# A change to a kernel

A Trainium2 kernel in Tile. Each change is traced through the code before it is run; then its result is given, and at the end why.

## The reference

~~~python
import numpy as np
import jax
import jax.numpy as jnp
def _softmax(x, axis=-1):
    return jax.nn.softmax(x, axis=axis)
def _gelu(x):
    return jax.nn.gelu(x, approximate=True)
def _silu(x):
    return jax.nn.silu(x)
def _sigmoid(x):
    return jax.nn.sigmoid(x)
def _layernorm(x, axis=-1, eps=1e-05):
    m = jnp.mean(x, axis=axis, keepdims=True)
    v = jnp.var(x, axis=axis, keepdims=True)
    return (x - m) / jnp.sqrt(v + eps)
def _scatter_add(tgt, idx, src, axis=0):
    return tgt.at[idx].add(src)
def _segment_sum(src, seg, n):
    return jax.ops.segment_sum(src, seg, n)
kernel_name = 'mk_cond_resid_d1_seqx_r4_d36b50'
def setup_inputs(seed: int=0):
    np.random.seed(seed)
    _w = jnp.asarray
    def _rec_inputs():
        import jax
        import jax.numpy as jnp
        _rk = jax.random.key(seed)
        x = -0.0005207 + 1.001 * jax.random.normal(jax.random.fold_in(_rk, 1), (8, 512, 256), jnp.float32)
        _lenS = 512 - jax.random.randint(jax.random.fold_in(_rk, 7), (8,), 0, max(1, 512 // 4) + 1, jnp.int32)
        _lenS2 = 512 - jax.random.randint(jax.random.fold_in(_rk, 8), (8,), 0, max(1, 512 // 4) + 1, jnp.int32)
        fside_Bx8_0 = jax.random.uniform(jax.random.fold_in(_rk, 11), (8, 8), jnp.float32, 0.0, 0.556406)
        condB_sharedgateprob = jax.random.uniform(jax.random.fold_in(_rk, 12), (8,), jnp.float32, 0.0, 0.794948)
        return (x, fside_Bx8_0, condB_sharedgateprob)
    x, fside_Bx8_0, condB_sharedgateprob = _rec_inputs()
    def _L0_cond_setup():
        import jax, jax.numpy as jnp
        import numpy as np
        E, B, S, D, F = (8, 2, 256, 256, 1024)
        key = jax.random.key(seed)
        ks = jax.random.split(key, 9)
        sc_d = 1.0 / np.sqrt(D)
        sc_f = 1.0 / np.sqrt(F)
        hidden_states = jax.random.normal(ks[0], (B, S, D), dtype=jnp.float32)
        gating_probs = jax.nn.softmax(jax.random.normal(ks[1], (B, E), dtype=jnp.float32), axis=-1)
        shared_gate_prob = jax.nn.sigmoid(jax.random.normal(ks[2], (B, 1), dtype=jnp.float32))
        Wg = jax.random.normal(ks[3], (E, D, F), dtype=jnp.float32) * sc_d
        Wu = jax.random.normal(ks[4], (E, D, F), dtype=jnp.float32) * sc_d
        Wd = jax.random.normal(ks[5], (E, F, D), dtype=jnp.float32) * sc_f
        Sg = jax.random.normal(ks[6], (D, F), dtype=jnp.float32) * sc_d
        Su = jax.random.normal(ks[7], (D, F), dtype=jnp.float32) * sc_d
        Sd = jax.random.normal(ks[8], (F, D), dtype=jnp.float32) * sc_f
        return {'hidden_states': hidden_states, 'gating_probs': gating_probs, 'shared_gate_prob': shared_gate_prob, 'Wg': Wg, 'Wu': Wu, 'Wd': Wd, 'Sg': Sg, 'Su': Su, 'Sd': Sd}
    _L0_cond_all = _L0_cond_setup()
    _L0_cond_in = {k: v for k, v in _L0_cond_all.items() if k in ('Wg', 'Wu', 'Wd', 'Sg', 'Su', 'Sd')}
    del _L0_cond_all
    return {'x': x, 'fside_Bx8_0': fside_Bx8_0, 'condB_sharedgateprob': condB_sharedgateprob, 'L0_cond_Wg': _L0_cond_in['Wg'], 'L0_cond_Wu': _L0_cond_in['Wu'], 'L0_cond_Wd': _L0_cond_in['Wd'], 'L0_cond_Sg': _L0_cond_in['Sg'], 'L0_cond_Su': _L0_cond_in['Su'], 'L0_cond_Sd': _L0_cond_in['Sd']}
def reference(x, fside_Bx8_0, condB_sharedgateprob, L0_cond_Wg, L0_cond_Wu, L0_cond_Wd, L0_cond_Sg, L0_cond_Su, L0_cond_Sd):
    import jax
    import jax.numpy as jnp
    def _L0_cond_ref(hidden_states, gating_probs, shared_gate_prob, Wg, Wu, Wd, Sg, Su, Sd):
        import jax, jax.numpy as jnp
        import numpy as np
        E, B, S, D, F = (8, 2, 256, 256, 1024)
        h = hidden_states
        g = jnp.einsum('bsd,edf->ebsf', h, Wg)
        u = jnp.einsum('bsd,edf->ebsf', h, Wu)
        expert_outs = jnp.einsum('ebsf,efd->ebsd', jax.nn.silu(g) * u, Wd)
        expert_output = jnp.einsum('be,ebsd->bsd', gating_probs, expert_outs)
        shared = jnp.einsum('bsf,fd->bsd', jax.nn.silu(h @ Sg) * (h @ Su), Sd)
        sg = shared_gate_prob[:, :, None]
        return (1.0 - sg) * expert_output + sg * shared
    x = x + _L0_cond_ref(x, fside_Bx8_0, condB_sharedgateprob[:, None], L0_cond_Wg, L0_cond_Wu, L0_cond_Wd, L0_cond_Sg, L0_cond_Su, L0_cond_Sd)
    return x
~~~

## The kernel

This version passes the check below.

~~~python
from contextlib import ExitStack
import concourse.bass as bass
import concourse.tile as tile
from concourse import mybir
from concourse.bass import ts
from concourse.masks import make_identity
from concourse._compat import with_exitstack
F32 = mybir.dt.float32
AF = mybir.ActivationFunctionType
ALU = mybir.AluOpType
PSUM = bass.MemoryType.PSUM
@with_exitstack
def kernel_body(
    ctx: ExitStack,
    tc: tile.TileContext,
    x: bass.AP,
    gates: bass.AP,
    shared_gate: bass.AP,
    Wg: bass.AP,
    Wu: bass.AP,
    Wd: bass.AP,
    Sg: bass.AP,
    Su: bass.AP,
    Sd: bass.AP,
    out: bass.AP,
):
    nc = tc.nc
    B, S, D = x.shape
    E, _, F = Wg.shape
    P = 128
    NT = S // P
    NE = E + 1
    NI = 4
    GRP = F // (NI * P)
    NH = B // NI
    CI = (0.0, 1.0, -1.0, 2.0)
    PAIRS = ((1, 0), (0, 2), (3, 0), (1, 2), (3, 1), (3, 2))
    STARRED = 3
    OWN = (0, 1, 2, 3)
    const = ctx.enter_context(tc.tile_pool(name="const", bufs=1))
    wpool = ctx.enter_context(tc.tile_pool(name="w", bufs=5))
    atpool = ctx.enter_context(tc.tile_pool(name="at", bufs=3))
    upool = ctx.enter_context(tc.tile_pool(name="u", bufs=3))
    xpool = ctx.enter_context(tc.tile_pool(name="xp", bufs=4))
    vpool = ctx.enter_context(tc.tile_pool(name="v", bufs=3))
    bpool = ctx.enter_context(tc.tile_pool(name="b", bufs=2))
    ppool = ctx.enter_context(tc.tile_pool(name="p", bufs=6))
    ddpool = ctx.enter_context(tc.tile_pool(name="dd", bufs=8))
    hpool = ctx.enter_context(tc.tile_pool(name="h", bufs=11))
    sumpool = ctx.enter_context(tc.tile_pool(name="sum", bufs=8))
    tpool = ctx.enter_context(tc.tile_pool(name="t", bufs=2))
    apool = ctx.enter_context(tc.tile_pool(name="ap", bufs=1))
    zpool = ctx.enter_context(tc.tile_pool(name="z", bufs=6))
    spool = ctx.enter_context(tc.tile_pool(name="s", bufs=4))
    dpool = ctx.enter_context(tc.tile_pool(name="d", bufs=2))
    iopool = ctx.enter_context(tc.tile_pool(name="io", bufs=2))
    dram = ctx.enter_context(
        tc.tile_pool(name="dram", bufs=1, space=bass.MemoryType.DRAM)
    )
    ps_g = ctx.enter_context(tc.tile_pool(name="ps_g", bufs=3, space=PSUM))
    ps_o = ctx.enter_context(tc.tile_pool(name="ps_o", bufs=1, space=PSUM))
    ident = const.tile([P, P], F32, name="ident")
    make_identity(nc, ident)
    gp = nc.gpsimd
    ve = nc.vector
    paced = [False]
    def behind_in_order(ins, name):
        tc.add_manual_dep(
            ins.ins, name,
            mybir.DependencyInfo(
                mybir.DependencyClass.NoSync, mybir.DependencyReason.DATA
            ),
        )
    def transfer(to, at):
        ins = nc.sync.dma_start(to, at)
        if paced[0]:
            traced = reversed(nc.cur_bb.bb.instructions)
            product = next(i for i in traced if i.engine == mybir.EngineType.PE)
            behind_in_order(ins, product.name)
    def weights(e):
        return (Wg[e], Wu[e], Wd[e]) if e < E else (Sg, Su, Sd)
    coef = const.tile([P, NE, B], F32, name="coef")
    gt = const.tile([P, B, E], F32, name="gt")
    sgt = const.tile([P, B], F32, name="sgt")
    def load_gates():
        nc.scalar.dma_start(
            gt.rearrange("p b e -> p (b e)"),
            gates.rearrange("b e -> (b e)").partition_broadcast(P),
        )
        nc.scalar.dma_start(sgt, shared_gate.partition_broadcast(P))
    def make_coef():
        rest = const.tile([P, B], F32, name="rest")
        gp.tensor_scalar(rest, sgt, -1.0, 1.0, ALU.mult, ALU.add)
        for e in range(E):
            gp.tensor_tensor(coef[:, e, :], gt[:, :, e], rest, ALU.mult)
        gp.tensor_copy(coef[:, E, :], sgt)
    scratch = {}
    back = {}
    xhub = {}
    xdram = {}
    turned = [False, False]
    po_next = [0]
    held = [False, False]
    def new_po(name, turns=False):
        k = po_next[0]
        if held[k]:
            k = 1 - k
        if not turns:
            po_next[0] = 1 - k
        return ps_o.tile([P, S], F32, tag=f"po{k}", name=name), k
    def turn(bank, blocks):
        for t, block in enumerate(blocks):
            nc.tensor.transpose(bank[:, ts(t, P)], block, ident)
    def load_rows(pool, tag, b):
        rows = []
        for c in range(2):
            if pool is not iopool:
                t = pool.tile([P, 2, D], F32, tag=tag, name=f"xin{b}_{c}")
            elif c == 0:
                both = pool.tile([P, NT, D], F32, tag=tag, name=f"xin{b}")
            if pool is iopool:
                t = both[:, 2 * c : 2 * c + 2]
            transfer(
                t, x[b].rearrange("(p t) d -> p t d", t=NT)[:, 2 * c : 2 * c + 2, :]
            )
            rows.append(t)
        return rows
    def squares(a, b, q):
        return a[b].rearrange("s (k q d) -> q s k d", k=2, d=32)[q]
    waiting = []
    def next_square():
        if waiting:
            transfer(*waiting.pop(0))
    def all_squares():
        while waiting:
            next_square()
    def load_turned(to, b):
        at = x[b].rearrange("(c r t) d -> r t c d", r=32, t=NT)
        for k in (1, 0):
            for q in range(4):
                waiting.append((
                    to[k][ts(q, 32)].rearrange("r (t c d) -> r t c d", t=NT, d=32),
                    at[:, :, :, ts(4 * k + q, 32)],
                ))
    def first_products(u, rows):
        xt = xhub[0, 0] = xpool.tile([P, 2, S], F32, tag="x", name="x0_0")
        banks = []
        for k in range(2):
            pt, n = new_po(f"ptx0_0_{k}")
            turned[n] = True
            banks.append(pt)
        for m in range(2):
            u.bank[0, 0, m] = new_bank(u, m, "c00")
        def half(t, c):
            return t.rearrange("d (l t h) -> d l t h", l=4, h=32)[:, :, 2 * c : 2 * c + 2]
        def bring(c, k):
            at = banks[k].rearrange("d (l t h) -> d t h l", l=4, h=32)
            for t in range(2):
                nc.tensor.transpose(at[:, 2 * c + t], rows[c][:, t, ts(k, P)], ident)
            (nc.scalar.copy if k else ve.tensor_copy)(half(xt[:, k], c), half(banks[k], c))
        def product(c, m):
            nc.tensor.matmul(
                half(u.bank[0, 0, m], c), u.raw[0][:, m, 0], half(xt[:, 0], c),
                start=c == 0, stop=True, skip_group_check=True,
            )
        bring(0, 0)
        bring(0, 1)
        product(0, 0)
        bring(1, 0)
        product(0, 1)
        bring(1, 1)
        product(1, 0)
        product(1, 1)
    def turn_x(h, rows):
        for i in range(1, NI):
            xt = xpool.tile([P, 2, S], F32, tag="x", name=f"x{h}_{i}")
            for n_, k in enumerate((1, 0)):
                pt, n = new_po(f"ptx{h}_{i}_{k}")
                at = pt.rearrange("d (l t h) -> d t h l", l=4, h=32)
                for t in range(NT):
                    nc.tensor.transpose(at[:, t], rows[i][t // 2][:, t % 2, ts(k, P)], ident)
                turned[n] = True
                if k == 1:
                    nc.scalar.copy(xt[:, 1], pt)
                else:
                    ve.scalar_tensor_tensor(
                        xt[:, 0], xt[:, 1], -CI[i], pt, ALU.mult, ALU.add
                    )
                if n_ == 1:
                    xhub[h, i] = xt
                yield
    def prepare(h):
        def tile_of(name):
            return iopool.tile([P, 2, S], F32, tag="io", name=f"{name}{h}")
        for i in range(NI):
            to = xdram[h, i] = dram.tile([P, 2, S], F32, tag=f"xd{h}_{i}", name=f"xd{h}_{i}")
            rows = [
                zpool.tile([P, S], F32, tag="z", name=f"xin{i}_{k}_{h}") for k in range(2)
            ]
            load_turned(rows, NI * h + i)
            yield
            yield
            all_squares()
            both = tile_of(f"xt{i}_")
            for k in (1, 0):
                ve.transpose(both[:, k], rows[k])
                if k == 0 and CI[i] != 0.0:
                    ve.scalar_tensor_tensor(
                        both[:, 0], both[:, 1], -CI[i], both[:, 0], ALU.mult, ALU.add
                    )
                yield
            yield
            for k in (1, 0):
                transfer(to[:, k], both[:, k])
            yield
        for p, (i, j) in enumerate(PAIRS):
            d = CI[i] - CI[j]
            to = dram.tile([P, 3, S], F32, tag=f"xs{h}_{p}", name=f"xs{h}_{p}")
            at = {}
            for n in (i, j):
                at[n] = tile_of(f"f{p}_{n}_")
                transfer(at[n], xdram[h, n])
            yield
            yield
            v, B_i, B_j = at[i][:, 0], at[i][:, 1], at[j][:, 1]
            gp.tensor_tensor(v, v, at[j][:, 0], ALU.subtract)
            yield
            for B_n in (B_j, B_i):
                if d != 1.0:
                    gp.tensor_scalar(B_n, B_n, d, 0.0, ALU.mult, ALU.add)
                gp.tensor_tensor(B_n, v, B_n, ALU.add)
                yield
            yield
            yield
            for k, made in enumerate((v, B_j, B_i)):
                transfer(to[:, k], made)
            scratch[h, p] = to
            yield
    def load_x(h, i):
        xhub[h, i] = xpool.tile([P, 2, S], F32, tag="x", name=f"x{h}_{i}")
        transfer(xhub[h, i], xdram[h, i])
    def x_difference(u, p):
        i, j = PAIRS[p]
        v = vpool.tile([P, S], F32, tag="v", name=f"v{u.name}_{p}")
        if (u.h, p) not in scratch:
            ins = ve.tensor_sub(v, xhub[u.h, i][:, 0], xhub[u.h, j][:, 0])
            if p >= 2:
                behind_in_order(ins, u.latest.ins.name)
        else:
            transfer(v, scratch[u.h, p][:, 0])
        u.V[p] = v
    def x_sums(u, p):
        i, j = PAIRS[p]
        v = u.V[p]
        b = bpool.tile([P, 2, S], F32, tag="b", name=f"b{u.name}_{p}")
        if (u.h, p) not in scratch:
            d = CI[i] - CI[j]
            B_i, B_j = xhub[u.h, i][:, 1], xhub[u.h, j][:, 1]
            if d == 1.0:
                made = [ve.tensor_add(b[:, 0], v, B_j)]
                gp.tensor_tensor(b[:, 1], v, B_i, ALU.add)
            else:
                made = [
                    ve.scalar_tensor_tensor(b[:, k], B_n, d, v, ALU.mult, ALU.add)
                    for k, B_n in enumerate((B_j, B_i))
                ]
            for ins in made if p else ():
                behind_in_order(ins, u.latest.ins.name)
            scratch[u.h, p] = dram.tile(
                [P, 3, S], F32, tag=f"xs{u.h}_{p}", name=f"xs{u.h}_{p}"
            )
            u.store.append((scratch[u.h, p], v, b))
        else:
            transfer(b, scratch[u.h, p][:, 1:3])
        u.VB[p] = b
    def store_forms(u):
        for to, v, b in u.store:
            transfer(to[:, 0], v)
            transfer(to[:, 1:3], b)
        u.store = []
    def touch_banks():
        banks = [
            pool.tile([P, S], F32, tag=tag, name=f"touch{tag}{k}")
            for pool, tag, n in ((ps_g, "g0", 3), (ps_g, "g1", 3), (ps_o, "po0", 1), (ps_o, "po1", 1))
            for k in range(n)
        ]
        zero = zpool.tile([P, 2 * S], mybir.dt.bfloat16, tag="z", name="zero")[:, :S]
        ve.memset(zero, 0.0)
        warm = const.tile([P, 1], F32, name="warm")
        nc.scalar.activation(warm, ident[:, 0:1], AF.Silu)
        for bank in banks:
            nc.tensor.matmul(bank, zero[:, 0:P], zero, start=True, stop=True)
    class Unit:
        pass
    units = []
    for h in range(NH):
        for e in range(NE):
            for g in range(GRP):
                u = Unit()
                u.n, u.h, u.e, u.g = len(units), h, e, g
                u.opens = e == 0 and g == 0
                u.closes = e == NE - 1 and g == GRP - 1
                u.name = f"{h}_{e}_{g}"
                u.raw, u.at, u.U, u.W, u.V, u.VB = {}, {}, {}, {}, {}, {}
                u.Ps, u.Ds, u.f, u.bank, u.h_ = {}, {}, {}, {}, {}
                u.sg, u.rows, u.cols, u.X, u.store = {}, {}, {}, {}, []
                u.sums = []
                u.ad, u.Ud, u.Wd, u.form = {}, {}, {}, {}
                units.append(u)
    def load_w(u, i, queue=transfer):
        if i not in u.raw:
            u.raw[i] = wpool.tile([P, 2, 2, P], F32, tag="w", name=f"w{u.name}_{i}")
        t = u.raw[i]
        known = (u.e, u.g, "at", i) in forms
        for m in range(2):
            block = weights(u.e)[m][:, ts(NI * u.g + i, P)]
            if known:
                queue(t[:, m, 0], block[0:P])
            else:
                queue(t[:, m], block.rearrange("(k p) f -> p k f", p=P))
        if known:
            queue(t[:, :, 1], forms[u.e, u.g, "at", i])
    forms = {}
    def keep_form(u, name, p, tile_):
        if u.h:
            return
        at = dram.tile(
            list(tile_.shape), F32, tag=f"f{name}{u.name}{p}", name=f"f{name}{u.name}_{p}"
        )
        forms[u.e, u.g, name, p] = at
        lag = 10 if name in ("ad", "Ud") else 4
        made.append((clock[0] + lag, at, tile_))
        made.sort(key=lambda m: m[0])
    made = []
    clock = [0]
    def store_made():
        clock[0] += 1
        while made and made[0][0] <= clock[0]:
            _, to, tile_ = made.pop(0)
            transfer(to, tile_)
    def known_form(u, name, p, tile_):
        if u.h == 0 or (u.e, u.g, name, p) not in forms:
            return False
        transfer(tile_, forms[u.e, u.g, name, p])
        return True
    def make_at(u, i):
        raw = u.raw[i]
        if CI[i] == 0.0 or u.h:
            u.at[i] = raw[:, :, 1]
            return
        t = atpool.tile([P, 2, P], F32, tag="at", name=f"at{u.name}_{i}")
        at_of(t, CI[i], raw[:, :, 0], raw[:, :, 1])
        u.at[i] = t
        keep_form(u, "at", i, t)
    def at_of(t, c, a, A):
        if c == -1.0:
            gp.tensor_tensor(t, A, a, ALU.subtract)
        else:
            gp.tensor_tensor(t, a, A, ALU.add)
            if c == 2.0:
                gp.tensor_tensor(t, t, a, ALU.add)
    def scale(U, d):
        if d != 1.0:
            gp.tensor_scalar(U, U, 1.0 / d, 0.0, ALU.mult, ALU.add)
    def w_difference(u, p):
        i, j = PAIRS[p]
        U = upool.tile([P, 2, P], F32, tag="u", name=f"u{u.name}_{p}")
        u.U[p] = U
        if not known_form(u, "U", p, U):
            gp.tensor_tensor(U, u.at[i], u.at[j], ALU.subtract)
            scale(U, CI[i] - CI[j])
            keep_form(u, "U", p, U)
    def w_sums(u, p):
        i, j = PAIRS[p]
        W = bpool.tile([P, 2, 2, P], F32, tag="wb", name=f"wb{u.name}_{p}", bufs=3)
        u.W[p] = W
        if known_form(u, "W", p, W):
            return
        gp.tensor_tensor(W[:, 0], u.U[p], u.raw[i][:, :, 0], ALU.subtract)
        gp.tensor_tensor(W[:, 1], u.raw[j][:, :, 0], u.U[p], ALU.subtract)
        keep_form(u, "W", p, W)
    def load_d(u):
        t = dpool.tile([P, NI, D], F32, tag="wd", name=f"wd{u.name}")
        r0 = NI * u.g * P
        transfer(
            t, weights(u.e)[2][r0 : r0 + NI * P].rearrange("(c p) d -> p c d", p=P)
        )
        u.raw_d = t
    def make_ad(u):
        a, A = u.raw_d[:, :, 0:P], u.raw_d[:, :, P : 2 * P]
        t = dpool.tile([P, NI - 1, P], F32, tag="ad", name=f"ad{u.name}")
        known = known_form(u, "ad", 0, t)
        for i in range(NI):
            u.ad[i] = A[:, i]
            if CI[i] != 0.0:
                u.ad[i] = t[:, i - 1]
                if not known:
                    at_of(u.ad[i], CI[i], a[:, i], A[:, i])
        if known:
            return
        keep_form(u, "ad", 0, t)
    def d_difference(u, p):
        i, j = PAIRS[p]
        lo, hi = min(i, j), max(i, j)
        made = u.form[p] = upool.tile(
            [P, 3, P], F32, tag="ud", name=f"ud{u.name}_{p}", bufs=6
        )
        u.Ud[p] = made[:, 0]
        u.Wd[p] = {lo: made[:, 1], hi: made[:, 2]}
        if known_form(u, "Ud", p, made):
            return
        gp.tensor_tensor(u.Ud[p], u.ad[i], u.ad[j], ALU.subtract)
        scale(u.Ud[p], CI[i] - CI[j])
    def d_sums(u, p):
        if u.h and (u.e, u.g, "Ud", p) in forms:
            return
        i, j = PAIRS[p]
        lo, hi = min(i, j), max(i, j)
        gp.tensor_tensor(
            u.form[p][:, 1:3],
            u.Ud[p].unsqueeze(1).to_broadcast([P, 2, P]),
            u.raw_d[:, lo : hi + 1 : hi - lo, 0:P],
            ALU.subtract,
        )
        keep_form(u, "Ud", p, u.form[p])
    def new_bank(u, m, name, spare=False):
        if spare and u.n == 0:
            turned[m] = False
            return ps_o.tile([P, S], F32, tag=f"po{m}", name=f"{name}{m}_{u.name}")
        return ps_g.tile([P, S], F32, tag=f"g{m}", name=f"{name}{m}_{u.name}")
    def finish(u, m, i, j, bank):
        if m == 0:
            s = spool.tile([P, S], F32, tag="sg", name=f"sg{i}{j}_{u.name}")
            nc.scalar.activation(s, bank, AF.Silu)
            u.sg[i, j] = s
        else:
            b = NI * u.h + j
            t = hpool.tile([P, S], F32, tag="h", name=f"h{i}{j}_{u.name}")
            u.latest = ve.scalar_tensor_tensor(
                t, u.sg[i, j], coef[:, u.e, b : b + 1], bank, ALU.mult, ALU.mult
            )
            u.h_[i, j] = t
    def P_step(u, i, m):
        if (i, i, m) not in u.bank:
            bank = u.bank[i, i, m] = new_bank(u, m, f"c{i}{i}", i == 3)
            nc.tensor.matmul(
                bank, u.raw[i][:, m, 0], xhub[u.h, i][:, 0], start=True, stop=True
            )
        bank = u.bank[i, i, m]
        if i < 3:
            t = ppool.tile([P, S], F32, tag="p", name=f"P{i}{m}_{u.name}")
            nc.scalar.copy(t, bank)
            u.Ps[i, m] = t
        for p, (k, j) in enumerate(PAIRS):
            if max(k, j) == i:
                o = u.Ps[min(k, j), m]
                t = o
                if i < 3:
                    t = zpool.tile([P, S], F32, tag="z", name=f"f{k}{j}{m}_{u.name}")
                if k == i:
                    ve.tensor_sub(t, o, bank)
                else:
                    ve.tensor_sub(t, bank, o)
                u.f[p, m] = t
    def Q_step(u, i, m):
        bank = u.bank[i, i, m]
        nc.tensor.matmul(
            bank, u.at[i][:, m], xhub[u.h, i][:, 1],
            start=False, stop=True, skip_group_check=True,
        )
        t = ddpool.tile([P, S], F32, tag="dd", name=f"D{i}{m}_{u.name}")
        u.Ds[i, m] = t
        if u.n == 0 and m == 1:
            nc.scalar.copy(t, bank)
        finish(u, m, i, i, bank)
        if u.n or m == 0:
            nc.scalar.copy(t, bank)
    def seed(u, p, ms=(0, 1)):
        i, j = PAIRS[p]
        for m in ms:
            u.bank[j, i, m] = new_bank(u, m, f"c{j}{i}")
            nc.scalar.copy(u.bank[j, i, m], u.f[p, m])
    def R1_step(u, p, m):
        i, j = PAIRS[p]
        bank = u.bank[j, i, m]
        nc.tensor.matmul(
            bank, u.U[p][:, m], u.V[p], start=False, stop=True, skip_group_check=True
        )
        other = new_bank(u, m, f"c{i}{j}")
        u.bank[i, j, m] = other
        u.latest = ve.tensor_sub(other, u.Ds[j, m], bank)
    def R_step(u, p, m, r):
        i, j = PAIRS[p] if r == 0 else PAIRS[p][::-1]
        bank = u.bank[i, j, m]
        nc.tensor.matmul(
            bank, u.W[p][:, r, m], u.VB[p][:, r],
            start=False, stop=True, skip_group_check=True,
        )
        if r == 1:
            u.latest = ve.tensor_add(bank, bank, u.Ds[j, m])
        finish(u, m, i, j, bank)
    def h_sums(u, p):
        i, j = PAIRS[p]
        if not starred(u, p):
            return
        u.X[p] = tpool.tile([P, S], F32, tag="t", name=f"X{p}_{u.name}")
        ve.tensor_sub(u.X[p], u.h_[j, i], u.h_[i, j])
        for k, l in ((i, j), (j, i)):
            for which, n in (("rows", k), ("cols", l)):
                u.sums.append((which, n, (k, l)))
    def add_sum(u):
        which, n, at = u.sums.pop(0)
        sums = getattr(u, which)
        first = n not in sums
        if first:
            sums[n] = sumpool.tile([P, S], F32, tag="sum", name=f"{which}{n}_{u.name}")
        gp.tensor_tensor(sums[n], u.h_[n, n] if first else sums[n], u.h_[at], ALU.add)
    def flush_sums(u, which, n):
        while any(w == which and k == n for w, k, _ in u.sums):
            add_sum(u)
    def starred(u, p):
        return u.n + 1 < len(units) or p < STARRED
    def closes(u, p):
        return ending(u) and starred(u, p) or u.n + 2 == len(units) and p >= STARRED
    def ending(u):
        return u.closes and u.h + 1 == NH
    kept = {}
    tied = {}
    def keep(u, acc, *keys):
        for key in keys:
            if key in acc:
                kept[key] = dram.tile(
                    [P, S], F32, tag=f"kept{key[0]}{key[1]}", name=f"kept{key[0]}{key[1]}"
                )
                transfer(kept[key], acc[key])
    def down(u, acc):
        opened = u.closes and u.h + 1 < NH
        def tile_of(key):
            acc[key] = apool.tile(
                [P, S], F32, tag=f"acc{key[0]}{key[1]}", name=f"acc{key[0]}{key[1]}_{u.h}"
            )
            return acc[key]
        def put(key, bank, s):
            if key not in acc:
                if s == 1.0:
                    nc.scalar.copy(tile_of(key), bank)
                else:
                    nc.scalar.mul(tile_of(key), bank, s)
            elif s == 1.0:
                ve.tensor_add(acc[key], bank, acc[key])
            elif s == -1.0:
                ve.tensor_sub(acc[key], acc[key], bank)
            else:
                ve.scalar_tensor_tensor(acc[key], bank, s, acc[key], ALU.mult, ALU.add)
        def seeded(key, w, b):
            po, k = new_po(f"{key[0]}{key[1]}_{u.name}")
            full = key in acc and not turned[k]
            turned[k] = False
            if full:
                nc.scalar.copy(po, acc[key])
            nc.tensor.matmul(
                po, w, b, start=not full, stop=True, skip_group_check=full
            )
            return po, full
        def carried(key, w, b):
            po, full = seeded(key, w, b)
            if full:
                nc.scalar.copy(acc[key], po)
            else:
                put(key, po, 1.0)
            return po if full else acc[key]
        def single(key, w, b):
            po, k = new_po(f"{key[0]}{key[1]}_{u.name}")
            turned[k] = False
            nc.tensor.matmul(po, w, b, start=True, stop=True)
            return po, k
        late = []
        def close_late():
            while late:
                p, i, j, d = late.pop(0)
                V = acc["V", p]
                if d == 1.0:
                    gp.tensor_tensor(acc["b", i], acc["b", i], V, ALU.add)
                    gp.tensor_tensor(acc["b", j], acc["b", j], V, ALU.subtract)
                else:
                    put(("b", i), V, 1.0)
                    put(("b", j), V, -1.0)
        def pair(p):
            i, j = PAIRS[p]
            d = CI[i] - CI[j]
            A, k = single(("r", p), u.Wd[p][i], u.h_[i, j])
            put(("B", j), A, d)
            held[k] = True
            close_late()
            yield
            args = u.Wd[p][j], u.h_[j, i]
            if p in OWN and not closes(u, p):
                carried(("S", p), *args)
            else:
                if p in OWN:
                    o, full = seeded(("S", p), *args)
                    if not full:
                        ve.tensor_add(o, o, acc["S", p])
                else:
                    o, _ = single(("s", p), *args)
                put(("B", i), o, -d)
                put(("V", p), o, -1.0)
            yield
            nc.tensor.matmul(
                A, u.Ud[p], u.X[p], start=False, stop=True, skip_group_check=True
            )
            put(("V", p), A, 1.0)
            if closes(u, p):
                late.append((p, i, j, d))
            held[k] = False
            po_next[0] = 1 - k
            if opened:
                keep(u, acc, ("V", p), ("S", p))
            yield
        if u.n == 0:
            order = (0, 1, 2, 3, 4, 5, "p0", "q0", "q1", "p1", "q2", "p2", "q3", "p3")
        elif u.n + 1 < len(units):
            order = (0, 1, 2, 3, 4, "p0", "q0", 5, "q1", "p1", "q2", "p2", "q3", "p3")
        else:
            order = (0, 1, 2, "q1", "q2", "p1", "q0", "p2", "p0", "q3", "p3")
        done = {}
        for what in order:
            if isinstance(what, int):
                yield from pair(what)
                continue
            close_late()
            i = int(what[1])
            if what[0] == "p":
                flush_sums(u, "rows", i)
                done[what] = carried(("b", i), u.raw_d[:, i, 0:P], u.rows[i])
            else:
                flush_sums(u, "cols", i)
                po, _ = single(("q", i), u.ad[i], u.cols[i])
                put(("B", i), po, 1.0)
                done[what] = po
            if opened:
                keep(u, acc, ("b" if what[0] == "p" else "B", i))
            if ending(u) and f"p{i}" in done and f"q{i}" in done:
                if CI[i] != 0.0:
                    put(("B", i), done[f"p{i}"], -CI[i])
                    tied["closing"] = nc.cur_bb.bb.instructions[-1].name
                for r in (0, 1):
                    ends[u.h, i, r] = acc["bB"[r], i]
            yield
    def load_back(h, i):
        if (h, i) not in back:
            xr = iopool.tile([P, S // 32, 2, 32], F32, tag="io", name=f"xr{h}_{i}")
            for q in range(4):
                waiting.append((xr[ts(q, 32)], squares(x, NI * h + i, q)))
            back[h, i] = xr
        return back[h, i]
    def turn_back(h, i, r):
        b = NI * h + i
        block = ends.pop((h, i, r))
        pt, n = new_po(f"pto{b}_{r}")
        turned[n] = True
        turn(pt, [block[:, ts(t, P)] for t in range(NT)])
        pt = pt.rearrange("p (t d) -> p t d", t=NT)
        for c, xr in enumerate(last_rows[i]):
            part = xr[:, :, ts(r, P)]
            ins = ve.tensor_add(part, pt[:, 2 * c : 2 * c + 2], part)
            behind_in_order(ins, tied["closing"])
    def close_rows(h):
        def pair_of(name):
            return iopool.tile([P, 2, S], F32, tag="io", name=f"{name}_{h}")
        for i in range(NI):
            y = pair_of(f"y{i}")
            for r in range(2):
                transfer(y[:, r], kept["bB"[r], i])
            yield
            for p, (k, j) in enumerate(PAIRS):
                if i not in (k, j):
                    continue
                s, d = 1.0 if i == k else -1.0, CI[k] - CI[j]
                vs = pair_of(f"vs{i}_{p}")
                transfer(vs[:, 0], kept["V", p])
                if p in OWN:
                    transfer(vs[:, 1], kept["S", p])
                yield
                yield
                if p in OWN:
                    ve.tensor_sub(vs[:, 0], vs[:, 0], vs[:, 1])
                    if i == k:
                        ve.scalar_tensor_tensor(
                            y[:, 1], vs[:, 1], -d, y[:, 1], ALU.mult, ALU.add
                        )
                    yield
                ve.scalar_tensor_tensor(y[:, 0], vs[:, 0], s, y[:, 0], ALU.mult, ALU.add)
                yield
            if CI[i] != 0.0:
                ve.scalar_tensor_tensor(
                    y[:, 1], y[:, 0], -CI[i], y[:, 1], ALU.mult, ALU.add
                )
            xr = load_back(h, i)
            yield
            yield
            all_squares()
            for r in range(2):
                t = zpool.tile([P, S], F32, tag="z", name=f"to{i}_{r}_{h}")
                ve.transpose(t, y[:, r])
                gp.tensor_tensor(
                    xr[:, :, r], t.rearrange("p (c d) -> p c d", d=32), xr[:, :, r], ALU.add
                )
                yield
            for q in range(4):
                waiting.append((squares(out, NI * h + i, q), xr[ts(q, 32)]))
            yield
            all_squares()
    last_rows = {}
    tails = {}
    def tail_banks(j, pools):
        tails[j] = [
            pool.tile([P, 2, D], F32, tag=tag, name=f"tail{j}_{c}")
            for c, (pool, tag) in enumerate(pools)
        ]
    def tail(u, i, j, first):
        for t in range(NT):
            bank = tails[j][t // 2][:, t % 2]
            nc.tensor.matmul(
                bank, u.h_[i, j][:, ts(t, P)], u.raw_d[:, i],
                start=first and t % 2 == 0, stop=True, skip_group_check=True,
            )
    def store_rows(j):
        b = NI * (NH - 1) + j
        for c, xr in enumerate(last_rows[j]):
            for t in (0, 1) if j == NI - 1 and c == 1 else (slice(0, 2),):
                if j in tails:
                    ve.tensor_add(xr[:, t], tails[j][c][:, t], xr[:, t])
                at = out[b].rearrange("(p c t) d -> p c t d", c=2, t=2)[:, c]
                transfer(at[:, t], xr[:, t])
    HUB_STEPS = [
        (what[0], int(what[1]), int(what[2]))
        for what in "Q00 Q01 P10 P11 P20 P21 Q10 Q11 Q20 Q21 P30 P31 R00 Q30 R01 Q31".split()
    ]
    FIRST_STEPS = [
        (what[0], int(what[1]), int(what[2]))
        for what in "Q00 Q01 P10 P11 P20 P21 Q10 P30 P31 Q11 Q20 Q21 R00 Q30 R01 Q31".split()
    ]
    def gate_up(u, nxt):
        def differences(p):
            if u.n:
                x_difference(u, p)
            w_difference(u, p)
        def sums(p):
            if u.n:
                x_sums(u, p)
            w_sums(u, p)
        for p, make in ((0, w_difference), (0, w_sums), (1, w_difference), (1, w_sums)):
            make(u, p)
        if u.n:
            make_at(u, 3)
        w_difference(u, 2)
        ahead = ((0, x_difference), (0, x_sums), (1, x_difference), (1, x_sums), (2, x_difference))
        if u.n:
            for p, make in ahead:
                make(u, p)
        step = 0
        for kind, i, m in HUB_STEPS if u.n else FIRST_STEPS:
            if (kind, i, m) == ("P", 3, 0) and u.n or (kind, i, m) == ("Q", 1, 0) and u.n == 0:
                seed(u, 0)
            if (kind, i, m) == ("R", 0, 0) and u.n == 0:
                seed(u, 1)
            if kind == "Q":
                Q_step(u, i, m)
            elif kind == "P":
                P_step(u, i, m)
                if u.n == 0 and m == 1 and i in (1, 3):
                    for p, make in ahead[:2] if i == 1 else ahead[2:3]:
                        make(u, p)
            else:
                R1_step(u, 0, m)
                if u.n == 0 and m == 1:
                    for p, make in ahead[3:]:
                        make(u, p)
            step += 1
            store_made()
            if step == 2 and u.n:
                make_ad(u)
            if step in (3, 5, 7, 9, 11, 13) and u.n:
                d_difference(u, (step - 3) // 2)
            if step in (4, 6, 8, 10, 12, 14) and u.n:
                d_sums(u, (step - 4) // 2)
            yield
        if u.n == 0:
            make_ad(u)
        for p in range(len(PAIRS)):
            last = p + 1 == len(PAIRS)
            if p + 3 < len(PAIRS):
                differences(p + 3)
            for k in ((0, 1, 2), (3,), (4,), (), (5,), ())[p] if u.n == 0 else ():
                d_difference(u, k)
                d_sums(u, k)
            if nxt is not None:
                if 1 <= p < 5:
                    load_w(nxt, p - 1)
                if 2 <= p < 5:
                    make_at(nxt, p - 2)
            store_forms(u)
            if p == 5 and nxt is not None:
                load_d(nxt)
            if not last and u.n:
                seed(u, p + 1)
            for m in range(2):
                if not last:
                    R1_step(u, p + 1, m)
                elif nxt is not None:
                    P_step(nxt, 0, m)
                yield
                for r in range(2):
                    R_step(u, p, m, r)
                    store_made()
                    if u.n == 0 and m == 0 and r == 1:
                        if p and not last:
                            x_sums(u, p + 1)
                        if p + 3 < len(PAIRS):
                            x_difference(u, p + 3)
                    if m == 1 and r == 1:
                        h_sums(u, p)
                        if p + 2 < len(PAIRS):
                            if u.n == 0:
                                seed(u, p + 2, (0,))
                            sums(p + 2)
                            if u.n == 0:
                                seed(u, p + 2, (1,))
                    yield
    HUB = "GGD" * 8
    BLOCK = "GGDGGDGGD"
    ORDER = HUB + BLOCK * 6
    FIRST = "TGGTGGTGG" + "G" * 16 + BLOCK * 5
    LAST = (
        HUB + BLOCK * 4 + "GDGDGDGDGDGD" + "GDGDBGBXGBBGBBGBB" + "SXXXXXSSS"
    )
    ENDS = [(1, 0), (1, 1), (2, 0), (2, 1), (0, 0), (0, 1), (3, 0), (3, 1)]
    TAILS = [
        (1, 3, ((ps_g, "g0"), (ps_g, "g1"))),
        (1, 2, ((ps_g, "g0"), (ps_g, "g0"))),
        (3, 2, None),
        (2, 1, ((ps_o, "po0"), (ps_o, "po1"))),
        (3, 1, None),
        (2, 3, None),
    ]
    STORES = [0, 2, 1, 3]
    TAKE = 22
    ends = {}
    AHEAD_AT = (8, 11, 14, 17, 20)
    CLOSE_AT = (5, 8, 11, 14, 17, 20, 23)
    HAND = {mybir.EngineType.PE, mybir.EngineType.Pool}
    by_hand, first_unit = ExitStack(), ExitStack()
    by_hand.enter_context(tc.manual_schedule(engines=HAND))
    first_unit.enter_context(
        tc.manual_schedule(engines={mybir.EngineType.Activation})
    )
    load_w(units[0], 0, nc.scalar.dma_start)
    load_gates()
    touch_banks()
    loaded = []
    for i in range(NI):
        loaded.append(load_rows(hpool, "h", i))
        if i:
            load_w(units[0], i)
    turning = turn_x(0, loaded)
    first_products(units[0], loaded[0])
    for m in range(2):
        P_step(units[0], 0, m)
    load_d(units[0])
    make_coef()
    for i in range(NI):
        make_at(units[0], i)
    behind, acc, ahead, closing = iter(()), {}, prepare(1), close_rows(0)
    for u in units:
        final = u.closes
        nxt = units[u.n + 1] if u.n + 1 < len(units) else None
        g = gate_up(u, nxt)
        nG = nD = 0
        for what in FIRST if u.n == 0 else LAST if nxt is None else ORDER:
            if what == "G":
                if nG == TAKE:
                    for _ in behind:
                        pass
                    if u.opens:
                        acc = {}
                    behind = down(u, acc)
                if final and nxt is not None and nG in (18, 21, 24, 27):
                    load_x(u.h + 1, (nG - 18) // 3)
                if nxt is None and nG == 40:
                    for i in range(NI):
                        last_rows[i] = load_rows(
                            *((zpool, "z") if i < 3 else (iopool, "io")), NI * u.h + i
                        )
                if nG > TAKE and nG % 2 == 0 or nxt is None:
                    for _ in range(2 if nxt is None else 1):
                        if u.sums:
                            add_sum(u)
                for _ in range(2 if u.n and units[u.n - 1].opens else 1):
                    if nG < TAKE and u.n and units[u.n - 1].sums:
                        add_sum(units[u.n - 1])
                next(g)
                nG += 1
                next_square()
            elif what == "T":
                for _ in range(2):
                    next(turning, None)
            elif what == "B":
                turn_back(u.h, *ENDS.pop(0))
            elif what == "X":
                i, j, pools = TAILS.pop(0)
                if pools:
                    tail_banks(j, pools)
                tail(u, i, j, bool(pools))
            elif what == "S":
                store_rows(STORES.pop(0))
            else:
                next(behind, None)
                nD += 1
                if u.n >= 2 and nD in AHEAD_AT:
                    next(ahead, None)
                if u.h and u.n % (NE * GRP) >= 2 and nD in CLOSE_AT and nxt is not None:
                    next(closing, None)
        for _ in g:
            pass
        if u.closes:
            for _ in ahead:
                pass
        if u.n + 2 == len(units):
            for _ in closing:
                pass
            all_squares()
        if u.n == 0:
            paced[0] = True
            first_unit.close()
        for _ in turning:
            pass
    by_hand.close()
_INS = [
    "x",
    "fside_Bx8_0",
    "condB_sharedgateprob",
    "L0_cond_Wg",
    "L0_cond_Wu",
    "L0_cond_Wd",
    "L0_cond_Sg",
    "L0_cond_Su",
    "L0_cond_Sd",
]
_OUTS = [((8, 512, 256), "float32")]
def kernel(**inputs):
    import numpy as _np
    import concourse.bacc as _bacc
    import concourse.tile as _tile
    from concourse import mybir as _mybir
    from concourse.bass_utils import run_bass_kernel_spmd as _run
    nc = _bacc.Bacc("TRN2", target_bir_lowering=False, num_devices=1)
    arrays, args = {}, []
    for name in _INS:
        a = _np.ascontiguousarray(inputs[name])
        arrays[f"in_{name}_dram"] = a
        args.append(nc.dram_tensor(f"in_{name}_dram", a.shape, _mybir.dt.from_np(a.dtype), kind="ExternalInput").ap())
    for i, (shape, dtype) in enumerate(_OUTS):
        dt = _mybir.dt.from_np(_np.dtype(dtype))
        args.append(nc.dram_tensor(f"out_{i}_dram", shape, dt, kind="ExternalOutput").ap())
    with _tile.TileContext(nc) as tc:
        kernel_body(tc, *args)
    r = _run(nc, [arrays], core_ids=[0])
    got = tuple(r.results[0][f"out_{i}_dram"] for i in range(len(_OUTS)))
    return got[0]
~~~

## The check

Each version is built for the chip and then run in the instruction-level simulator with its race detector on. The run must end, and the outputs must be finite and agree with the reference within bounds. A version can fail by a data race, a semaphore race, a deadlock, NaN or inf, wrong values, a read of memory that it has not written, or a refusal by the build. The simulator fills memory that was never written with NaN and refuses most reads of bytes that still belong to an earlier tile. Tile gives a tile its slot at its first write; tiles of one tag take their slots in the order in which the code first writes them, while other ready work may be reordered; a deadlock over slots is found when the kernel is built.

## Change 1, to the kernel above

~~~diff
--- before.py
+++ after.py
@@ -135,7 +135,8 @@
         while waiting:
             next_square()
     def load_turned(to, b):
-        at = x[b].rearrange("(c r t) d -> r t c d", r=32, t=NT)
+        order = "(r t c)" if b == NI * (NH - 1) else "(c r t)"
+        at = x[b].rearrange(f"{order} d -> r t c d", r=32, t=NT)
         for k in (1, 0):
             for q in range(4):
                 waiting.append((
@@ -637,12 +638,13 @@
                 flush_sums(u, "cols", i)
                 po, _ = single(("q", i), u.ad[i], u.cols[i])
                 put(("B", i), po, 1.0)
+                tied["column"] = nc.cur_bb.bb.instructions[-1].name
                 done[what] = po
             if opened:
                 keep(u, acc, ("b" if what[0] == "p" else "B", i))
             if ending(u) and f"p{i}" in done and f"q{i}" in done:
                 if CI[i] != 0.0:
-                    put(("B", i), done[f"p{i}"], -CI[i])
+                    put(("B", i), acc["b", i], -CI[i])
                     tied["closing"] = nc.cur_bb.bb.instructions[-1].name
                 for r in (0, 1):
                     ends[u.h, i, r] = acc["bB"[r], i]
@@ -725,6 +727,17 @@
                 bank, u.h_[i, j][:, ts(t, P)], u.raw_d[:, i],
                 start=first and t % 2 == 0, stop=True, skip_group_check=True,
             )
+    def turn_squares(h, i):
+        xr = back[h, i]
+        for r in (1, 0):
+            t = zpool.tile([P, S], F32, tag="z", name=f"to{i}_{r}_{h}")
+            behind_in_order(ve.transpose(t, ends.pop((h, i, r))), tied["column"])
+            gp.tensor_tensor(
+                xr[:, :, r], t.rearrange("p (c d) -> p c d", d=32), xr[:, :, r], ALU.add
+            )
+    def store_squares(h, i):
+        for q in range(4):
+            transfer(squares(out, NI * h + i, q), back[h, i][ts(q, 32)])
     def store_rows(j):
         b = NI * (NH - 1) + j
         for c, xr in enumerate(last_rows[j]):
@@ -833,9 +846,9 @@
     ORDER = HUB + BLOCK * 6
     FIRST = "TGGTGGTGG" + "G" * 16 + BLOCK * 5
     LAST = (
-        HUB + BLOCK * 4 + "GDGDGDGDGDGD" + "GDGDBGBXGBBGBBGBB" + "SXXXXXSSS"
+        HUB + BLOCK * 4 + "GDGDGDGDGDGD" + "GDGDVBGBXGQBBGGBB" + "XXXXXSSS"
     )
-    ENDS = [(1, 0), (1, 1), (2, 0), (2, 1), (0, 0), (0, 1), (3, 0), (3, 1)]
+    ENDS = [(1, 0), (1, 1), (2, 0), (2, 1), (3, 0), (3, 1)]
     TAILS = [
         (1, 3, ((ps_g, "g0"), (ps_g, "g1"))),
         (1, 2, ((ps_g, "g0"), (ps_g, "g0"))),
@@ -844,7 +857,7 @@
         (3, 1, None),
         (2, 3, None),
     ]
-    STORES = [0, 2, 1, 3]
+    STORES = [2, 1, 3]
     TAKE = 22
     ends = {}
     AHEAD_AT = (8, 11, 14, 17, 20)
@@ -888,7 +901,8 @@
                 if final and nxt is not None and nG in (18, 21, 24, 27):
                     load_x(u.h + 1, (nG - 18) // 3)
                 if nxt is None and nG == 40:
-                    for i in range(NI):
+                    load_back(u.h, 0)
+                    for i in range(1, NI):
                         last_rows[i] = load_rows(
                             *((zpool, "z") if i < 3 else (iopool, "io")), NI * u.h + i
                         )
@@ -912,6 +926,10 @@
                 if pools:
                     tail_banks(j, pools)
                 tail(u, i, j, bool(pools))
+            elif what == "V":
+                turn_squares(u.h, 0)
+            elif what == "Q":
+                store_squares(u.h, 0)
             elif what == "S":
                 store_rows(STORES.pop(0))
             else:
~~~

### Trace

1. The hunks in order.
 - `load_turned`: the row order changes to `(r t c)` when b equals `NI * (NH - 1)`. It touches DRAM reads of x and the `z` tiles.
 - `down`: `tied["column"]` is set after each q put, and the closing put reads `acc["b", i]` instead of `done[...]`.
 - `turn_squares` and `store_squares` are new: two `z` tiles, one `io` tile, DVE transposes, Pool adds, four SP stores.
 - `LAST`, `ENDS`, `STORES` drop batch slot 0 from the turn_back path and add V and Q.
 - At nG == 40, `load_back(u.h, 0)` replaces `last_rows[0]`.
 - The dispatch gains V and Q.

2. Row order. B=8 and NI=4 give NH=2, so the test is b == 4, which is h=1, i=0. The view is [32,4,4,32] under either order, so the DMA shape is unchanged. After `ve.transpose(both[:, k], rows[k])`, column (t*4+c)*32+r holds token c*128+r*4+t under the old order. With C = t*4+c it holds token r*16+C under the new one. Does batch 4 then disagree with batches 5, 6 and 7, with which it is combined? `x_difference`, the seeds, `h_sums` and the accumulators all act column by column, and a matmul contracts partitions only. `coef[:, u.e, b : b + 1]` is constant over columns. Column n of slot j therefore always belongs to one token of batch j, and the pairing across batches may be any permutation. The question closes.

3. Who else relies on batch 4's old order? `turn_back` and `last_rows` use `(p t)` with column t*128+p, but slot 0 leaves that path. The tails are (1,3),(1,2),(3,2),(2,1),(3,1),(2,3), with second index 3, 2 or 1, so none writes slot 0 rows. Pairs touching 0 are p = 0, 1, 2, all below `STARRED`, so slot 0's result lies wholly in acc b0 and B0.

4. The way back. The transpose puts y[q*32+d, C*32+r] at t[q*32+r, C*32+d]. `squares` feeds `xr[ts(q, 32)]` as [32,16,2,32] from 512 rows, so partition q*32+r, block C holds token r*16+C with feature k*128+q*32+d. First element: q=0, r=0, C=0 is token 0. Middle: r=16, C=8 is token 264 on both sides. Last: r=31, C=15 is token 511. Index k is r of `ends`, with b for features 0-127 and B for 128-255, as `turn_back` also splits them. The four stores cover all 256 features of out[4], and nothing else writes out[4]. Values agree.

5. Are the ends ready at V? D steps in LAST before nG reaches 22: 8 in HUB plus 3 in the first BLOCK. Afterwards: 9 + 6 + 2 = 17 before V. `down` for the last unit yields 3*3 for its pairs plus 8 for q1 q2 p1 q0 p2 p0 q3 p3, also 17. So every `ends` key exists, and `tied["column"]` names the q3 add on DVE, whose key B3 already exists. Can anything still alter acc b0 or B0? `late` is emptied at q1, q0's put precedes, p0's copy precedes, and CI[0] is 0. Both tiles are final.

6. Counts. The new tail "GDGDVBGBXGQBBGGBB" has 6 G, 2 D, 6 B, 1 X; `ENDS` has 6. "XXXXXSSS" gives 5 X and 3 S; `TAILS` has 6 and `STORES` 3. G totals 16+24+6+6 = 52, equal to gate_up's 16+36. No pop runs out.

7. The closing put. In the last order p1, p2 and p3 each come after their q, so `acc["b", i]` was just set by `nc.scalar.copy(acc[key], po)` from the very bank formerly read. In the not-full case `carried` returned acc already. The operand is now SBUF fp32 with start partition 0, the same quadrant as the other input, so it also stays clear of the two-quadrant hang that the Trainium skill's page VectorE: DVE Perf Modes describes. Tile tracks the ACT-to-DVE dependency.

8. xr bytes. `load_back(1, 0)` queues four transfers; key (1,0) is new. `waiting` was drained by `all_squares()` after the previous unit. next_square runs at nG 40, 41, 42, 43, and V follows nG 47, so all 128 partitions are written before Pool reads them, with dependencies tracked.

9. Slots. `io` has 2 bufs; in order of first write the tiles are last_rows[3], then xr, and no later `io` tile comes. The close_rows tiles were finished one unit earlier. Could `z` deadlock? It has 6 bufs: last_rows 1 and 2 take 4, and the two `to` tiles take 2. Earlier `f` tiles in `z` are those of (1,0), (0,2), (1,2), the last seeded in the p=2 block at about nG 28. They free on their own progress, so no live tile must wait for a later one. Sizes stay 2 KiB for `z` and 4 KiB for `io`.

10. Engine order. PE and Pool follow code order. The V adds on Pool wait for DVE transposes, which wait for q3's add and earlier PE work, and for xr loads. `u.sums` is already empty, since flushes for rows and cols 0-3 are done, so no later Pool add lies behind them that PE needs. The manual edge points to an earlier DVE instruction; no cycle forms. Pool touches only SBUF operands t and xr, which is legal.

11. PSUM. Six turn_backs instead of eight still flip `po_next` an even number of times; the X needing `po0` and `po1` comes after all of them. The first X still follows three G of the final stretch. Adjacent "GG" merely runs two gate_up steps whose banks were taken earlier. No bank order inverts.

12. Store. Q transfers read xr after both Pool adds, tracked by Tile, and queue on SP after every load. Loads no longer follow, so a waiting store blocks only stores.

13. Weighing: no fault was found. The riskiest access is the add of the transposed block into xr, closed by token r*16+C on both sides and by the loads at nG 40-43. A remaining doubt is the handle returned by `ve.transpose`, whose definition is not printed. The forecast is that the version passes.

Verdict before the run: it passes the check (chance of passing: 88 in 100).

### Result

The version passed the check. It also gave the right result on a Trainium2 chip.

## Why change 1 passed

A near version gave wrong values:

~~~text
output 0 (8, 512, 256): relative error 2.423e-01 (under 2e-2 is asked for); farthest at (4, 257, 170): -1.5552654266357422 for 1.8794479370117188
~~~

From that version to this one:

~~~diff
--- before.py
+++ after.py
@@ -136,5 +136,6 @@
             next_square()
     def load_turned(to, b):
-        at = x[b].rearrange("(c r t) d -> r t c d", r=32, t=NT)
+        order = "(r t c)" if b == NI * (NH - 1) else "(c r t)"
+        at = x[b].rearrange(f"{order} d -> r t c d", r=32, t=NT)
         for k in (1, 0):
             for q in range(4):
~~~

The weakest place is the return of batch 4. `store_squares` writes through `squares(out, ...)`, which takes partition q*32+r, block C as token r*16+C, and nothing in `turn_squares` reorders columns. So the columns must already have been loaded in that order. The line `order = "(r t c)" if b == NI * (NH - 1) else "(c r t)"` does this: with C = t*4+c, column C*32+r holds token r*16+t*4+c.

Batches 5, 6 and 7 keep `(c r t)`. That is harmless, because the products between batches work column by column and each of those batches goes home through `turn_back` and `tail`, which match `(p t)` rows.

The near version differs only in this load order. There column C*32+r holds token c*128+r*4+t, while `xr` and the store still mean r*16+C. Only tokens 0 and 511 coincide, so 510 of batch 4's 512 rows get another token's result added to their own x. The message's worst place is batch 4, token 257, which is r=16, C=1, so t=0, c=1: it received the result of token 192. The values are finite and wrong, with no race. The rule, that load order and store order must be the same map, comes from the code.

The trace in hindsight. The forecast was right. Steps 2 and 4 decided it: the load map gives token r*16+C, and the transpose with `squares` gives the same on the way out. Step 3 supplied the other half, that nothing else handles batch 4 in the old order. The recounts hold: 17 resumptions of `down` before V, 52 G, 6 B, 6 X, 3 S, square loads at nG 40 to 43, and V after nG 47. Step 13's doubt rested on an unprinted definition, the handle that `ve.transpose` returns; the passing build settles that `behind_in_order` accepts it. Step 9's slot argument is borne out, since the build found no deadlock.

To carry over. When one batch's way out is switched to another layout, follow a token's column from its load pattern through the transposes to the store pattern, and check that both ends name the same token.
